# A change to a kernel

A Trainium2 kernel in Tile for eight cores. Each change is traced through the code before it is run; then its result is given, and at the end why.

## The inputs

From the reference program:

~~~python
kernel_name = 'mk_sandwich_d1_jaxref_r4_087db0'
_drawn_inputs = setup_float32
def setup_float32(seed: int=0):
    np.random.seed(seed)
    _w = jnp.asarray
    def _L0_attn_setup():
        import jax, jax.numpy as jnp
        import numpy as np
        N_EMBED = 512
        N_HEAD = 16
        HEAD_DIM = N_EMBED // N_HEAD
        def _rotate(x):
            x1, x2 = jnp.split(x, 2, axis=-1)
            return jnp.concatenate((-x2, x1), axis=-1)
        key = jax.random.key(0)
        k1, k2, k3 = jax.random.split(key, 3)
        B, T = (2, 512)
        x = jax.random.normal(k1, (B, T, N_EMBED), dtype=jnp.float32)
        w_attn = jax.random.normal(k2, ((N_HEAD + 2) * HEAD_DIM, N_EMBED), dtype=jnp.float32) * 0.02
        w_out = jax.random.normal(k3, (N_EMBED, N_EMBED), dtype=jnp.float32) * 0.02
        return {'x': x, 'w_attn': w_attn, 'w_out': w_out}
    _L0_attn_in = _L0_attn_setup()
    def _L0_ffn_setup():
        import jax, jax.numpy as jnp
        import numpy as np
        key = jax.random.key(0)
        k1, k2, k3, k4 = jax.random.split(key, 4)
        B, S, D_IN, D_OUT = (4, 1024, 512, 512)
        x = jax.random.normal(k1, (B, S, D_IN), dtype=jnp.float32)
        weight = jax.random.normal(k2, (D_OUT, D_IN), dtype=jnp.float32) * 0.02
        scale_weight = jax.random.uniform(k3, (D_OUT,), dtype=jnp.float32, minval=0.5, maxval=1.5)
        bias = jax.random.normal(k4, (D_OUT,), dtype=jnp.float32) * 0.02
        return {'x': x, 'weight': weight, 'scale_weight': scale_weight, 'bias': bias}
    _L0_ffn_in = _L0_ffn_setup()
    _d = {'L0_attn_x': _L0_attn_in['x'], 'L0_attn_w_attn': _L0_attn_in['w_attn'], 'L0_attn_w_out': _L0_attn_in['w_out'], 'L0_ffn_weight': _L0_ffn_in['weight'], 'L0_ffn_scale_weight': _L0_ffn_in['scale_weight'], 'L0_ffn_bias': _L0_ffn_in['bias']}
    _x0 = _d['L0_attn_x']
    _d['L0_attn_x'] = jax.random.normal(jax.random.fold_in(jax.random.key(0), 1), (1, 2048, 512), dtype=_x0.dtype)
    del _x0
    return _d
def setup_float32(seed=0):
    import zlib
    import numpy as np
    out = dict(_drawn_inputs(seed))
    spreads = {}
    factors = {}
    for name, (base, spread) in spreads.items():
        noise = np.random.default_rng([zlib.crc32(name.encode()), seed]).standard_normal(out[name].shape)
        drawn = base * np.exp(spread * noise) if base else spread * noise
        out[name] = jnp.asarray(drawn.astype(out[name].dtype))
    for name, factor in factors.items():
        out[name] = (out[name] * factor).astype(out[name].dtype)
    return out
def setup_inputs():
    return {k: jnp.asarray(v).astype(jnp.bfloat16) for k, v in setup_float32(0).items()}
~~~

## The kernel

This version passes the check below.

~~~python
import heapq
import numpy as np
import ml_dtypes
from concourse import mybir
import concourse.bass as bass
from concourse.libnrt import PhysicalAddress, get_dma_mask_from_physical, logical_to_physical_core_id
BF = mybir.dt.bfloat16
F32 = mybir.dt.float32
ACTF = mybir.ActivationFunctionType
ALU = mybir.AluOpType
ENG = mybir.EngineType
GROUPS = [list(range(8))]
PSUM = bass.MemoryType.PSUM
EPS = 1e-5
SCALE = 32.0 ** -0.5
CHUNKS = [(0, 0, 128), (1, 0, 64), (1, 64, 64)]
SLOW = [(0, 0, 128), (1, 0, 128)]
ALL = CHUNKS + SLOW
SAFE = 36.0
def input_shard_spec():
    return {"L0_attn_x": (None, ("core_a", "core_b", "hbm"), None)}
def _tables():
    d = 32
    pos = np.asarray(10000.0 ** ((-2.0 * np.arange(0, d, 2) - 1.0) / d), dtype=np.float32)
    ang = np.arange(2048, dtype=np.float32)[:, None] * pos[None, :]
    rot = np.concatenate((ang, ang), axis=-1)
    cos, sin = np.cos(rot), np.sin(rot)
    tab = np.stack([np.tile(cos.T, (4, 1)), np.tile(sin.T, (4, 1))])
    tab = tab.reshape(2, 128, 8, 2, 128).transpose(2, 1, 3, 0, 4).reshape(8, 128, 512)
    rm = np.zeros((128, 128), np.float32)
    for m in range(128):
        if m % 32 < 16:
            rm[m + 16, m] = -1.0
        else:
            rm[m - 16, m] = 1.0
    mats = np.concatenate([np.eye(128, dtype=np.float32), rm], axis=1)
    pair = []
    for nb in (2, 4):
        q = 128 // nb
        pair.append((np.arange(128)[:, None] % q == np.arange(128)[None, :] % q).astype(np.float32) / nb)
    bones = np.kron(np.eye(4, dtype=np.float32), np.ones((32, 32), np.float32))
    return (tab.astype(ml_dtypes.bfloat16), mats.astype(ml_dtypes.bfloat16), np.concatenate(pair, axis=1), bones.astype(ml_dtypes.bfloat16))
def kernel(tc, ins, outs):
    nc = tc.nc
    x = ins["L0_attn_x"]
    wa = ins["L0_attn_w_attn"]
    wo = ins["L0_attn_w_out"]
    wf = ins["L0_ffn_weight"]
    sw = ins["L0_ffn_scale_weight"]
    bi = ins["L0_ffn_bias"]
    out = outs[0]
    tab_np, mats_np, pair_np, bones_np = _tables()
    tab_d = nc.inline_tensor(tab_np, name="rope_tab")
    mats_d = nc.inline_tensor(mats_np, name="id_rot")
    bones_d = nc.inline_tensor(bones_np, name="bones")
    pair_d = nc.inline_tensor(pair_np, name="pairs")
    with (
        tc.tile_pool(name="sb", bufs=1) as sb,
        tc.tile_pool(name="wk", bufs=2) as wk,
        tc.tile_pool(name="ps", bufs=1, space=PSUM) as ps,
    ):
        every = sb.tile([128, 8, 320], BF, name="every")
        stats = sb.tile([128, 8, 2], F32, name="stats")
        rbs = [sb.tile([128, 8, 4 * qc], BF, name=f"rb{n}") for n, (_, _, qc) in enumerate(ALL)]
        with tc.collective(
            replica_groups=GROUPS,
            shared_outs=[every[:], stats[:]] + [rb[:] for rb in rbs],
            sems=2 + len(ALL),
        ) as cc:
            with tc.manual_schedule(engines={ENG.PE, ENG.Activation, ENG.DVE, ENG.Pool, ENG.SP}):
                _body(tc, nc, sb, wk, ps, cc, every, rbs, x, wa, wo, wf, sw, bi, out, tab_d, mats_d, pair_d, bones_d, stats)
def _body(tc, nc, sb, wk, ps, cc, every, rbs, x, wa, wo, wf, sw, bi, out, tab_d, mats_d, pair_d, bones_d, stats):
    xr = x[0]
    mats = sb.tile([128, 256], BF, name="mats")
    ident, rotm = mats[:, 0:128], mats[:, 128:256]
    xs = [sb.tile([128, 512], BF, name=f"xs{t}") for t in range(2)]
    wkv = sb.tile([64, 512], BF, name="wkv")
    wq = [sb.tile([128, 512], BF, name=f"wq{g}") for g in range(4)]
    tab = sb.tile([128, 2, 2, 128], BF, name="tab")
    pairm = sb.tile([128, 256], F32, name="pairm")
    won = sb.tile([128, 4, 512], BF, name="won")
    wfn = sb.tile([128, 4, 512], BF, name="wfn")
    swt = sb.tile([128, 4], BF, name="swt")
    ball = sb.tile([128, 512], BF, name="ball")
    ones = sb.tile([128, 32], BF, name="ones")
    nc.vector.memset(ones[:], 1.0)
    zero = sb.tile([128, 512], BF, name="zero")
    nc.vector.memset(zero[:], 0.0)
    epsc = sb.tile([128, 1], F32, name="epsc")
    nc.vector.memset(epsc[:], EPS)
    mhalf = sb.tile([128, 1], F32, name="mhalf")
    nc.vector.memset(mhalf[:], -0.5)
    mask = sb.tile([128, 2], F32, name="mask")
    for i in range(4):
        nc.vector.memset(mask[32 * i:32 * i + 32, 0:1], 1.0 - i % 2)
        nc.vector.memset(mask[32 * i:32 * i + 32, 1:2], float(i % 2))
    kz = [sb.tile([128, 16, 128], BF, name=f"kz{pr}") for pr in range(2)]
    vs = sb.tile([128, 16, 32], BF, name="vs")
    nc.sync.dma_start(out=xs[0][:], in_=xr[0:128, :])
    nc.scalar.dma_start(out=mats[:], in_=mats_d[:, :])
    nc.sync.dma_start(out=xs[1][:], in_=xr[128:256, :])
    nc.scalar.dma_start(out=wkv[:], in_=wa[512:576, :])
    nc.scalar.preload_act_table_set("natural_log_exp_and_others")
    for g in range(4):
        nc.sync.dma_start(out=wq[g][:], in_=wa[g * 128:(g + 1) * 128, :])
    pid = nc.gpsimd.partition_id()
    nc.gpsimd.dma_start(out=tab[:].rearrange("p a b c -> p (a b c)"), in_=tab_d[bass.ds(pid, 1)].rearrange("o p f -> (o p) f"))
    vpid = nc.vector.partition_id()
    nc.sync.dma_start(out=won[:], in_=wo.rearrange("(t p) i -> p t i", p=128))
    nc.sync.dma_start(out=wfn[:], in_=wf.rearrange("(t p) i -> p t i", p=128))
    nc.sync.dma_start(out=pairm[:], in_=pair_d[:, :])
    bones = sb.tile([128, 128], BF, name="bones")
    nc.sync.dma_start(out=bones[:], in_=bones_d[:, :])
    with nc.allow_non_contiguous_dma(reason="512 scale values, one per weight row"):
        nc.sync.dma_start(out=swt[:], in_=sw.rearrange("(t p) -> p t", p=128))
    nc.sync.dma_start(out=ball[:], in_=bi.rearrange("(o f) -> o f", o=1).to_broadcast([128, 512]))
    xes = {}
    for n, (t, qo, qc) in enumerate(CHUNKS):
        nb, W = 128 // qc, 4 * qc
        if nb == 1:
            xes[n] = xs[t]
            continue
        xe = sb.tile([128, W], BF, name=f"xe{n}")
        for cb in range(nb):
            nc.sync.dma_start(out=xe[cb * qc:(cb + 1) * qc, :], in_=xr[t * 128 + qo:t * 128 + qo + qc, cb * W:(cb + 1) * W])
        xes[n] = xe
    def misc(shape, dt, name):
        return ps.tile(shape, dt, name=name, tag="misc", bufs=2)
    def rsqrt_of(v, name):
        r = wk.tile([128, 1], F32, name=name)
        nc.gpsimd.tensor_tensor(r[:], v, mhalf[:], ALU.pow)
        return r
    def act_rsqrt(v, name):
        lg = wk.tile([128, 1], F32, name="lg")
        nc.scalar.activation(lg[:], v, ACTF.Ln, bias=epsc[:, 0:1])
        r = wk.tile([128, 1], F32, name=name)
        nc.scalar.activation(r[:], lg[:], ACTF.Exp, scale=-0.5)
        return r
    wqT = sb.tile([128, 4, 4, 128], BF, name="wqT")
    wkT = sb.tile([128, 4, 4, 32], BF, name="wkT")
    wvT = sb.tile([128, 4, 32], BF, name="wvT")
    xnT = sb.tile([128, 4, 256], BF, name="xnT")
    QT = sb.tile([128, 2, 4, 128], BF, name="QT")
    mine = sb.tile([128, 320], BF, name="mine")
    def ln_tile(t):
        st = wk.tile([128, 6], F32, name="st")
        nc.vector.bn_stats(st[:], xs[t][:])
        mv = sb.tile([128, 2], F32, name=f"xmv{t}")
        nc.vector.bn_aggr(mv[:], st[:])
        rs = act_rsqrt(mv[:, 1:2], "rs")
        return mv, rs
    def xn_tile(t, mv, rs):
        xn = wk.tile([128, 512], BF, name="xn")
        nc.vector.tensor_scalar(xn[:], xs[t][:], mv[:, 0:1], rs[:, 0:1], ALU.subtract, ALU.mult)
        return xn
    def spin(m, w=None):
        w = misc([128, 512], F32, "spin") if w is None else w
        for _ in range(m):
            nc.tensor.matmul(w[:], zero[:, 0:128], zero[:], start=True, stop=True)
    def xT_tile(t, xn):
        px = misc([128, 4, 128], BF, "px")
        for c in range(4):
            nc.tensor.transpose(px[:, c, :], xn[:, c * 128:(c + 1) * 128], ident)
        nc.vector.tensor_copy(xnT[:, :, t * 128:(t + 1) * 128], px[:])
    def xt(t, c):
        return xnT[:, c, t * 128:(t + 1) * 128]
    def wq_T(g, pw, eng):
        for c in range(4):
            nc.tensor.transpose(pw[:, c, :], wq[g][:, c * 128:(c + 1) * 128], ident)
        if eng:
            nc.vector.tensor_copy(wqT[:, g], pw)
        else:
            nc.scalar.copy(wqT[:, g], pw)
    def k_mm(t, kv):
        for c in range(4):
            nc.tensor.matmul(kv[:, 0:128], wkT[:, c].rearrange("p r d -> p (r d)"), xt(t, c), start=c == 0, stop=c == 3)
    def v_mm(t, kv):
        for c in range(4):
            nc.tensor.matmul(kv[:, 256:288], xt(t, c), wvT[:, c], start=c == 0, stop=c == 3)
    def k_copy(kv):
        ka = wk.tile([128, 128], BF, name="ka")
        nc.scalar.copy(ka[:], kv[:, 0:128])
        return ka
    def k_rot(t, kv, ka):
        nc.tensor.matmul(kv[:, 128:256], rotm, ka[:], start=True, stop=True)
        nc.scalar.copy(mine[:, 256 + t * 32:288 + t * 32], kv[:, 256:288])
        cos, sin = tab[:, t, 0, :], tab[:, t, 1, :]
        k1 = wk.tile([128, 128], BF, name="k1")
        k2 = wk.tile([128, 128], BF, name="k2")
        nc.vector.tensor_tensor(k1[:], ka[:], cos, ALU.mult)
        nc.vector.tensor_tensor(k2[:], kv[:, 128:256], sin, ALU.mult)
        nc.vector.tensor_tensor(mine[:, t * 128:(t + 1) * 128], k1[:], k2[:], ALU.add)
    def q_mm(t, qp, gs):
        for g in gs:
            for c in range(4):
                nc.tensor.matmul(qp[:, g * 128:(g + 1) * 128], wqT[:, g, c, :], xt(t, c), start=c == 0, stop=c == 3)
    def q_copy(qp, gs, on_act):
        n = len(gs)
        qa = wk.tile([128, n, 128], BF, name="qa")
        src = qp[:, gs[0] * 128:(gs[-1] + 1) * 128].rearrange("p (g q) -> p g q", g=n)
        if on_act:
            nc.scalar.copy(qa[:], src)
        else:
            nc.vector.tensor_copy(qa[:], src)
        return qa
    def q_rot(t, qr, qa, gs):
        n = len(gs)
        qr = qr[:, gs[0] * 128:(gs[-1] + 1) * 128]
        nc.tensor.matmul(qr, rotm, qa[:].rearrange("p g q -> p (g q)"), start=True, stop=True)
        q1 = wk.tile([128, n, 128], BF, name="q1")
        q2 = wk.tile([128, n, 128], BF, name="q2")
        cb = tab[:, t, 0, :].unsqueeze(1).to_broadcast([128, n, 128])
        sbc = tab[:, t, 1, :].unsqueeze(1).to_broadcast([128, n, 128])
        nc.vector.tensor_tensor(q1[:], qa[:], cb, ALU.mult)
        nc.vector.tensor_tensor(q2[:], qr.rearrange("p (g q) -> p g q", g=n), sbc, ALU.mult)
        nc.vector.tensor_tensor(QT[:, t, gs[0]:gs[-1] + 1, :], q1[:], q2[:], ALU.add)
    def kT(kb, pr, ii):
        return kz[pr][64 * ii:64 * ii + 64, kb, :]
    def vv(kb):
        return vs[:, kb, :]
    def spread(j, src):
        kk = src[:, 0:256].rearrange("p (b k) -> p b k", b=2)
        for pr in range(2):
            nc.vector.tensor_scalar(kz[pr][:, 2 * j:2 * j + 2, :], kk, mask[:, pr:pr + 1], None, ALU.mult)
        nc.vector.tensor_copy(vs[:, 2 * j:2 * j + 2, :], src[:, 256:320].rearrange("p (b d) -> p b d", b=2))
    bankA = ps.tile([128, 512], F32, name="bankA", tag="bankA", bufs=1)
    bankB = ps.tile([128, 512], F32, name="bankB", tag="bankB", bufs=1)
    spin(7)
    l0 = ln_tile(0)
    pk = misc([128, 4, 64], BF, "pk")
    for c in range(4):
        nc.tensor.transpose(pk[:, c, :], wkv[:, c * 128:(c + 1) * 128], ident[0:64, 0:64])
    nc.scalar.copy(wkT[:], pk[:, :, 0:32].unsqueeze(2).to_broadcast([128, 4, 4, 32]))
    nc.scalar.copy(wvT[:], pk[:, :, 32:64])
    l1 = ln_tile(1)
    xn0 = xn_tile(0, *l0)
    pw0 = ps.tile([128, 2, 4, 256], BF, name="pw0", tag="sc", bufs=2)
    wq_T(0, pw0[:, 0, :, 0:128], 0)
    pw1 = ps.tile([128, 2, 4, 256], BF, name="pw1", tag="sc", bufs=2)
    wq_T(1, pw1[:, 0, :, 0:128], 0)
    xT_tile(0, xn0)
    spin(1, bankB)
    xn1 = xn_tile(1, *l1)
    k_mm(0, bankA)
    v_mm(0, bankA)
    ka0 = k_copy(bankA)
    spin(1, bankB)
    xT_tile(1, xn1)
    k_rot(0, bankA, ka0)
    spin(1, bankB)
    k_mm(1, bankB)
    v_mm(1, bankB)
    ka1 = k_copy(bankB)
    pw2 = misc([128, 4, 128], BF, "pw")
    wq_T(2, pw2[:], 1)
    qpA = ps.tile([128, 2, 512], F32, name="qpA", tag="sc", bufs=2)
    q_mm(0, qpA[:, 0], (0, 1))
    k_rot(1, bankB, ka1)
    inc = cc.remote_dma_broadcast_einops(every[:], mine[:], remote_sem=cc.sems[0], repeat="R p f -> S p R f")
    cc.wait_inc(cc.sems[0], inc, acquire=[every[:]])
    pw3 = misc([128, 4, 128], BF, "pw")
    wq_T(3, pw3[:], 1)
    qa0 = q_copy(qpA[:, 0], (0, 1), True)
    qpB = ps.tile([128, 2, 512], F32, name="qpB", tag="sc", bufs=2)
    q_mm(0, qpB[:, 0], (2, 3))
    q_rot(0, qpA[:, 1], qa0, (0, 1))
    qb0 = q_copy(qpB[:, 0], (2, 3), True)
    q_mm(1, bankA, (0, 1))
    q_rot(0, qpB[:, 1], qb0, (2, 3))
    spread(0, mine)
    q_mm(1, bankA, (2, 3))
    spin(2, bankB)
    qa1 = q_copy(bankA, (0, 1, 2, 3), True)
    def q_tile1():
        qr = misc([128, 512], F32, "qr1")
        q_rot(1, qr, qa1, (0, 1, 2, 3))
        yield 1
    def spread_rest():
        for j in range(1, 8):
            spread(j, every[:, bass.ds((vpid + j) & 7, 1), :].rearrange("p o f -> p (o f)"))
            if j > 1:
                yield 3
    woT = sb.tile([128, 4, 512], BF, name="woT")
    wfT = sb.tile([128, 4, 512], BF, name="wfT")
    bc = sb.tile([128, 512], F32, name="bc")
    preps = {}
    def prep_bias():
        st = wk.tile([128, 6], F32, name="wst")
        nc.vector.bn_stats(st[:], ball[:])
        mv = wk.tile([128, 2], F32, name="wmv")
        nc.vector.bn_aggr(mv[:], st[:])
        nc.vector.tensor_scalar(bc[:], ball[:], mv[:, 0:1], None, ALU.subtract)
        yield 1
    def prep_weights():
        for src, dst in ((won, woT), (wfn, wfT)):
            if src is wfn:
                for t in range(4):
                    nc.gpsimd.tensor_scalar(wfn[:, t], wfn[:, t], swt[:, t:t + 1], None, ALU.mult)
            for c in range(4):
                pw = misc([128, 4, 128], BF, "pw2")
                for t in range(4):
                    nc.tensor.transpose(pw[:, t, :], src[:, t, c * 128:(c + 1) * 128], ident)
                flat = pw[:].rearrange("p t o -> p (t o)")
                st = wk.tile([128, 6], F32, name="wst")
                nc.vector.bn_stats(st[:], flat)
                mv = wk.tile([128, 2], F32, name="wmv")
                nc.vector.bn_aggr(mv[:], st[:])
                nc.vector.tensor_scalar(dst[:, c], flat, mv[:, 0:1], None, ALU.subtract)
                yield 3
    def pair(nb):
        return pairm[:, (nb // 2 - 1) * 128:(nb // 2) * 128]
    def prep_group(n):
        t, qo, qc = ALL[n]
        nb, W = 128 // qc, 4 * qc
        xc0 = sb.tile([128, W], F32, name=f"xc0_{n}")
        if nb == 1:
            mean = l0[0] if t == 0 else l1[0]
            nc.vector.tensor_scalar(xc0[:], xs[t][:], mean[:, 0:1], None, ALU.subtract)
            preps[n] = xc0, mean, bc
            return
        mean = sb.tile([128, 1], F32, name=f"mean{n}")
        bl = sb.tile([128, W], F32, name=f"bl{n}")
        for cb in range(nb):
            p = slice(cb * qc, (cb + 1) * qc)
            nc.gpsimd.tensor_copy(bl[p, :], bc[p, cb * W:(cb + 1) * W])
        st = wk.tile([128, 6], F32, name="wst")
        nc.vector.bn_stats(st[:], xes[n][:])
        mv = wk.tile([128, 2], F32, name="wmv")
        nc.vector.bn_aggr(mv[:], st[:])
        yield 2
        pm = misc([128, 1], F32, "pm")
        nc.tensor.matmul(pm[:], pair(nb), mv[:, 0:1], start=True, stop=True)
        nc.vector.tensor_copy(mean[:], pm[:])
        nc.vector.tensor_scalar(xc0[:], xes[n][:], mean[:, 0:1], None, ALU.subtract)
        preps[n] = xc0, mean, bl
    def inv_rms(v, qc, name, psum=False, tail=False):
        nb, W = 128 // qc, 4 * qc
        acc = wk.tile([128, 1], F32, name="ssq")
        if psum and not tail:
            st = wk.tile([128, 6], F32, name="est")
            nc.vector.bn_stats(st[:], v)
            mv = wk.tile([128, 2], F32, name="emv")
            nc.vector.bn_aggr(mv[:], st[:])
            nc.vector.tensor_scalar(acc[:], mv[:, 0:1], mv[:, 0:1], mv[:, 1:2], ALU.mult, ALU.add)
        elif psum:
            jk = wk.tile([128, W], F32, name="jk")
            nc.scalar.activation(jk[:], v, ACTF.Square, scale=float(W) ** -0.5, accum_out=acc[:])
        else:
            jk = wk.tile([128, W], F32, name="jk")
            nc.vector.scalar_tensor_tensor(jk[:], v, 1.0 / W, v, ALU.mult, ALU.mult, accum_out=acc[:])
        return acc, name
    def finish_rms(h, nb, tail=False):
        acc, name = h
        src = acc
        if nb > 1:
            src = misc([128, 1], F32, "pm")
            nc.tensor.matmul(src[:], pair(nb), acc[:], start=True, stop=True)
        if tail:
            return act_rsqrt(src[:], name)
        ve = wk.tile([128, 1], F32, name="eve")
        nc.vector.tensor_scalar_add(ve[:], src[:], EPS)
        return rsqrt_of(ve[:], name)
    ats = {}
    def banks(c):
        N = 4 * CHUNKS[c][2]
        if N == 512:
            return bankA[:, 0:N], bankB[:, 0:N]
        b = bankA if c % 2 else bankB
        return b[:, 0:N], b[:, N:2 * N]
    def clear(c):
        N = 4 * CHUNKS[c][2]
        b = bankA if c % 2 else bankB
        for i in range(4):
            nc.tensor.matmul(b[32 * i:32 * i + 32, 0:2 * N], zero[:, 0:32], zero[:, 0:2 * N], start=True, stop=False, tile_position=(0, 32 * i))
    def normalize(c):
        qc = CHUNKS[c][2]
        N = 4 * qc
        ats[c] = sb.tile([128, 4, qc], BF, name=f"at{c}")
        pv, sm = banks(c)
        if N == 512:
            pe = sb.tile([128, N], F32, name="pe")
            se = sb.tile([128, N], F32, name="se")
            nc.vector.tensor_copy(pe[:], pv)
            nc.vector.tensor_copy(se[:], sm)
            pv, sm = pe[:], se[:]
        rc = wk.tile([128, N], F32, name="rc")
        if c == len(CHUNKS) - 1:
            lg = wk.tile([128, N], F32, name="lgs")
            nc.scalar.activation(lg[:], sm, ACTF.Ln)
            nc.scalar.activation(rc[:], lg[:], ACTF.Exp, scale=-1.0)
        else:
            nc.vector.reciprocal(rc[:], sm)
        nc.vector.tensor_tensor(ats[c][:].rearrange("p g q -> p (g q)"), pv, rc[:], ALU.mult)
    def epilogue(n):
        t, qo, qc = ALL[n]
        nb, W = 128 // qc, 4 * qc
        at = ats[n]
        tail = n == len(CHUNKS) - 1
        xc0, mean, bl = preps[n]
        def room(shape, dt, name):
            if tail:
                return ps.tile(shape, dt, name=name, tag="sc", bufs=2)
            return misc(shape, dt, name)
        y = room([128, W], F32, "y")
        for g in range(4):
            for cb in range(nb):
                p = slice(cb * qc, (cb + 1) * qc)
                nc.tensor.matmul(y[p, :], at[:, g, :], woT[:, g, cb * W:(cb + 1) * W], start=g == 0, stop=g == 3)
            if not tail and g < 3 and (nb == 1 or g == 1):
                yield 1
        h = inv_rms(y[:], qc, "r1", psum=True, tail=tail)
        yield 2
        r1 = finish_rms(h, nb, tail)
        xc = wk.tile([128, W], BF, name="xc")
        nc.vector.scalar_tensor_tensor(xc[:], y[:], r1[:, 0:1], xc0[:], ALU.mult, ALU.add)
        h = inv_rms(xc[:], qc, "r2")
        yield 3
        J = W // 128
        pt = room([128, J, 128], BF, "pxt")
        for j in range(J):
            nc.tensor.transpose(pt[:, j, :], xc[:, j * 128:(j + 1) * 128], ident)
        xcT = wk.tile([128, J, 128], BF, name="xcT")
        nc.vector.tensor_copy(xcT[:], pt[:])
        yield 1
        r2 = finish_rms(h, nb, tail)
        x1 = wk.tile([128, W], F32, name="x1")
        nc.vector.tensor_scalar(x1[:], xc[:], mean[:, 0:1], None, ALU.add)
        z = room([128, W], F32, "z")
        for c in range(4):
            ci, j = divmod(c, J)
            for cb in range(nb):
                p = slice(cb * qc, (cb + 1) * qc)
                nc.tensor.matmul(z[p, :], xcT[:, j, ci * qc:(ci + 1) * qc], wfT[:, c, cb * W:(cb + 1) * W], start=c == 0, stop=c == 3)
            if not tail and c < 3 and (nb == 1 or c == 1):
                yield 1
        zt = wk.tile([128, W], F32, name="zt")
        nc.vector.scalar_tensor_tensor(zt[:], z[:], r2[:, 0:1], bl[:], ALU.mult, ALU.add)
        h = inv_rms(zt[:], qc, "r3")
        yield 3
        r3 = finish_rms(h, nb, tail)
        ot = sb.tile([128, W], BF, name=f"ot{n}")
        nc.vector.scalar_tensor_tensor(ot[:], zt[:], r3[:, 0:1], x1[:], ALU.mult, ALU.add)
        send(n, ot)
    def send(n, ot):
        t, qo, qc = ALL[n]
        nb, W = 128 // qc, 4 * qc
        rb = rbs[n]
        sem = cc.sems[2 + n]
        orow = out[0].rearrange("(r q) d -> q r d", r=8)
        q0 = t * 128 + qo
        if n >= len(CHUNKS):
            inc = cc.remote_dma_broadcast_einops(rb[:], ot[:], remote_sem=sem, repeat="R p f -> S p R f")
            cc.wait_inc(sem, inc, acquire=[rb[:]])
            nc.gpsimd.dma_start(out=orow[q0:q0 + qc], in_=rb[:])
            return
        for arm in tc.SwitchCoreId([ENG.Pool, ENG.SP], n=128):
            r = arm.logical % 8
            root = logical_to_physical_core_id(arm.logical - r, arm.node_id_4)
            if r:
                pa = PhysicalAddress.from_phys(root, node_id=arm.node_id_4)
                cc.remote_dma(
                    rb[:, r, :], ot[:], remote_sem=sem, pid=pa.pnc, routing_id=pa.rid,
                    dma_engine_mask=get_dma_mask_from_physical(arm.pa.phys, root),
                )
            else:
                cc.wait_entry_barrier(synchronizes=[rb[:]])
                tot = 0
                for rr in range(1, 8):
                    src = logical_to_physical_core_id(arm.logical + rr, arm.node_id_4)
                    tot += bin(get_dma_mask_from_physical(src, root)).count("1")
                ov = orow[q0:q0 + qc].rearrange("q r (cb f) -> cb q r f", cb=nb)
                for cb in range(nb):
                    nc.sync.dma_start(out=ov[cb, :, 0, :], in_=ot[cb * qc:(cb + 1) * qc, :])
                cc.wait_inc(sem, tot, acquire=[rb[:]])
                for cb in range(nb):
                    nc.sync.dma_start(out=ov[cb, :, 1:8, :], in_=rb[cb * qc:(cb + 1) * qc, 1:8, :])
    flag = sb.tile([1, 1], mybir.dt.int32, name="flag")
    AX = mybir.AxisListType.X
    def bound():
        st = sb.tile([128, 2], F32, name="st_mine")
        m2 = sb.tile([128, 2], F32, name="st_q")
        identf = sb.tile([128, 128], F32, name="identf")
        nc.gpsimd.tensor_copy(identf[:], ident)
        jobs = (
            (mine[:, 0:256], st[:, 1:2], 256),
            (QT[:, 0].rearrange("p g q -> p (g q)"), m2[:, 0:1], 512),
            (QT[:, 1].rearrange("p g q -> p (g q)"), m2[:, 1:2], 512),
        )
        for src, dst, n in jobs:
            sq = wk.tile([128, 512], BF, name="sq")
            nc.gpsimd.tensor_tensor(sq[:, 0:n], src, src, ALU.mult)
            yield 5
            pn = misc([128, 512], F32, "pn")
            nc.tensor.matmul(pn[:, 0:n], bones[:], sq[:, 0:n], start=True, stop=True)
            nc.vector.reduce_max(dst, pn[:, 0:n], AX)
        nc.vector.tensor_tensor(st[:, 0:1], m2[:, 0:1], m2[:, 1:2], ALU.max)
        inc = cc.remote_dma_broadcast_einops(stats[:], st[:], remote_sem=cc.sems[1], repeat="R p f -> S p R f")
        cc.wait_inc(cc.sems[1], inc, acquire=[stats[:]])
        yield 20
        mx = sb.tile([128, 2], F32, name="st_max")
        nc.vector.reduce_max(mx[:], stats[:].rearrange("p r c -> p c r"), AX)
        pr = sb.tile([128, 1], F32, name="st_prod")
        nc.vector.tensor_tensor(pr[:], mx[:, 0:1], mx[:, 1:2], ALU.mult)
        yield 2
        pb = misc([1, 128], F32, "pb")
        nc.tensor.matmul(pb[:], pr[:], identf[:], start=True, stop=True)
        worst = sb.tile([1, 1], F32, name="worst")
        nc.vector.reduce_max(worst[:], pb[:], AX)
        nc.vector.tensor_scalar(flag[:], worst[:], (SAFE / SCALE) ** 2, None, ALU.is_le)
    def slow_head(t, g, i, at):
        p = slice(32 * i, 32 * i + 32)
        ss = [ps.tile([128, 2, 512], F32, name="ss", tag="sc", bufs=2) for _ in range(2)]
        mx = wk.tile([128, 3], F32, name="smx")
        P = wk.tile([128, 2, 1024], BF, name="sP")
        sums = wk.tile([128, 4], F32, name="ssum")
        for h in range(2):
            for j in range(2):
                kb = 8 * h + 4 * j
                nc.tensor.matmul(
                    ss[h][:, j, :], QT[p, t, g, :], kz[i % 2][p, kb:kb + 4, :].rearrange("p b k -> p (b k)"),
                    start=True, stop=True, tile_position=(32 * i, 0),
                )
            nc.vector.reduce_max(mx[:, h:h + 1], ss[h][:].rearrange("p j k -> p (j k)"), AX)
        nc.vector.tensor_scalar(mx[:, 2:3], mx[:, 0:1], mx[:, 1:2], -SCALE, ALU.max, ALU.mult)
        for h in range(2):
            nc.scalar.activation(
                P[:, h, :], ss[h][:].rearrange("p j k -> p (j k)"), ACTF.Exp, bias=mx[:, 2:3], scale=SCALE,
                accum_out=sums[:, h:h + 1],
            )
        nc.vector.tensor_tensor(sums[:, 2:3], sums[:, 0:1], sums[:, 1:2], ALU.add)
        nc.vector.reciprocal(sums[:, 3:4], sums[:, 2:3])
        nc.vector.tensor_scalar(P[:], P[:], sums[:, 3:4], None, ALU.mult)
        pT = wk.tile([128, 16, 128], BF, name="sPT")
        for b in range(4):
            tr = misc([128, 4, 128], BF, "str")
            for c in range(4):
                kb = 4 * b + c
                nc.tensor.transpose(tr[:, c, :], P[:, kb // 8, (kb % 8) * 128:(kb % 8 + 1) * 128], ident)
            nc.vector.tensor_copy(pT[:, 4 * b:4 * b + 4, :], tr[:])
        o = misc([128, 128], F32, "so")
        for kb in range(16):
            nc.tensor.matmul(o[p, :], vs[:, kb, :], pT[:, kb, :], start=kb == 0, stop=kb == 15, tile_position=(0, 32 * i))
        nc.vector.tensor_copy(at[p, g, :], o[p, :])
    def slow_path():
        for t in range(2):
            n = len(CHUNKS) + t
            ats[n] = sb.tile([128, 4, 128], BF, name=f"at{n}")
            for g in range(4):
                for i in range(4):
                    slow_head(t, g, i, ats[n])
            for _ in prep_group(n):
                pass
            for _ in epilogue(n):
                pass
    stream = []
    for n, (t, qo, qc) in enumerate(CHUNKS):
        nk = 128 // qc
        for kg in range(16 // nk):
            for pr in range(2):
                stream.append((n, kg, pr, kg == 16 // nk - 1 and pr == 1))
    def scores(k):
        n, kg, pr, _ = stream[k]
        t, qo, qc = CHUNKS[n]
        N, nk = 4 * qc, 128 // qc
        s = ps.tile([128, 2, 512], F32, name="s", tag="sc", bufs=2)
        for kk in range(nk):
            for ii in range(2):
                nc.tensor.matmul(
                    s[:, ii, kk * N:(kk + 1) * N],
                    kT(kg * nk + kk, pr, ii),
                    QT[64 * ii:64 * ii + 64, t, :, qo:qo + qc],
                    start=True, stop=True,
                )
        return s
    U = len(stream)
    def gather(n, k, pt, which):
        _, kg, pr, _ = stream[k]
        qc = CHUNKS[n][2]
        N, nk = 4 * qc, 128 // qc
        for kk in range(nk):
            for ii in range(2):
                i = pr + 2 * ii
                kb = kg * nk + kk
                acc = banks(n)[which]
                yield (acc[32 * i:32 * i + 32], ones[:] if which else vv(kb), pt[:, ii, kk * N:(kk + 1) * N], i, kb == 0 and n == 0, kb == 15 and (n == 0 or which == (0 if k == U - 1 else 1)))
    def accumulate(*lists):
        lists = [list(v) for v in lists]
        for j in range(max(len(v) for v in lists)):
            for v in lists:
                for dst, w, p, i, first, end in v[j // 2 * 2:j // 2 * 2 + 2] if j % 2 == 0 else ():
                    nc.tensor.matmul(dst, w, p, start=first, stop=end, tile_position=(0, 32 * i))
    def finish(c, k):
        normalize(c)
        start_bg(k + {512: 7, 256: 3, 128: 2}[4 * CHUNKS[c][2]], epilogue(c))
    heap = []
    seq = [0]
    def run_bg(k):
        while heap and heap[0][0] <= k:
            due, _, g = heapq.heappop(heap)
            d = next(g, None)
            if d is not None:
                seq[0] += 1
                heapq.heappush(heap, (max(due, k) + d, seq[0], g))
    def start_bg(k, g):
        seq[0] += 1
        heapq.heappush(heap, (k, seq[0], g))
    sr = spread_rest()
    next(sr)
    start_bg(0, sr)
    start_bg(1, q_tile1())
    start_bg(5, bound())
    start_bg(6, prep_weights())
    start_bg(8, prep_bias())
    start_bg(20, prep_group(0))
    start_bg(24, prep_group(1))
    start_bg(40, prep_group(2))
    U = len(stream)
    held = None
    sq = {0: scores(0), 1: scores(1)}
    for k in range(U):
        n, kg, pr, last = stream[k]
        s = sq.pop(k)
        pt = wk.tile([128, 2, 512], BF, name="pt", bufs=4)
        nc.scalar.activation(pt[:], s[:], ACTF.Exp, scale=SCALE)
        if k + 2 < U:
            sq[k + 2] = scores(k + 2)
        if held and held[0] != n:
            accumulate(gather(*held, 1))
            finish(held[0], k)
            held = None
        if kg == 0 and pr == 0 and n:
            clear(n)
        if k == U - 1:
            accumulate(gather(*held, 1), gather(n, k, pt, 1))
            accumulate(gather(n, k, pt, 0))
        else:
            accumulate(gather(n, k, pt, 0), gather(*held, 1) if held else ())
        held = (n, k, pt)
        run_bg(k)
    finish(held[0], U)
    engines = [ENG.PE, ENG.Activation, ENG.DVE, ENG.Pool]
    ok = nc.values_load(flag[0:1, 0:1], engines=engines, min_val=0, max_val=1)
    while heap:
        run_bg(heap[0][0])
    with tc.If(ok == 0, preferred_fallthrough_block=False):
        slow_path()
~~~

## The check

Each version is built for the chip and then run in the instruction-level simulator with its race detector on. The run must end, and the outputs must be finite and agree with the reference within bounds. A version can fail by a data race, a semaphore race, a deadlock, NaN or inf, wrong values, a read of memory that it has not written, or a refusal by the build. The simulator fills memory that was never written with NaN and refuses most reads of bytes that still belong to an earlier tile. Tile gives a tile its slot at its first write; tiles of one tag take their slots in the order in which the code first writes them, while other ready work may be reordered; a deadlock over slots is found when the kernel is built.

## Change 1, to the kernel above

~~~diff
--- before.py
+++ after.py
@@ -61,15 +61,16 @@
     ):
         every = sb.tile([128, 8, 320], BF, name="every")
         stats = sb.tile([128, 8, 2], F32, name="stats")
+        fold = sb.tile([128, 8, 256], BF, name="fold")
         rbs = [sb.tile([128, 8, 4 * qc], BF, name=f"rb{n}") for n, (_, _, qc) in enumerate(ALL)]
         with tc.collective(
             replica_groups=GROUPS,
-            shared_outs=[every[:], stats[:]] + [rb[:] for rb in rbs],
-            sems=2 + len(ALL),
+            shared_outs=[every[:], stats[:], fold[:]] + [rb[:] for rb in rbs],
+            sems=3 + len(ALL),
         ) as cc:
             with tc.manual_schedule(engines={ENG.PE, ENG.Activation, ENG.DVE, ENG.Pool, ENG.SP}):
-                _body(tc, nc, sb, wk, ps, cc, every, rbs, x, wa, wo, wf, sw, bi, out, tab_d, mats_d, pair_d, bones_d, stats)
-def _body(tc, nc, sb, wk, ps, cc, every, rbs, x, wa, wo, wf, sw, bi, out, tab_d, mats_d, pair_d, bones_d, stats):
+                _body(tc, nc, sb, wk, ps, cc, every, rbs, x, wa, wo, wf, sw, bi, out, tab_d, mats_d, pair_d, bones_d, stats, fold)
+def _body(tc, nc, sb, wk, ps, cc, every, rbs, x, wa, wo, wf, sw, bi, out, tab_d, mats_d, pair_d, bones_d, stats, fold):
     xr = x[0]
     mats = sb.tile([128, 256], BF, name="mats")
     ident, rotm = mats[:, 0:128], mats[:, 128:256]
@@ -391,6 +392,123 @@
         else:
             nc.vector.reciprocal(rc[:], sm)
         nc.vector.tensor_tensor(ats[c][:].rearrange("p g q -> p (g q)"), pv, rc[:], ALU.mult)
+    onesd = sb.tile([128, 128], BF, name="onesd")
+    tailc = {}
+    def prep_fold():
+        nc.gpsimd.memset(onesd[:], 1.0 / 512)
+        wfm = sb.tile([128, 4, 64], BF, name="wfm")
+        nc.vector.tensor_copy(wfm[:], wfT[:, :, bass.ds(vpid * 64, 64)])
+        yield 1
+        cs = misc([128, 64], F32, "cs")
+        for c in range(4):
+            nc.tensor.matmul(cs[:], onesd[:], wfm[:, c, :], start=c == 0, stop=c == 3)
+        wfc = sb.tile([128, 4, 64], BF, name="wfc")
+        nc.vector.tensor_tensor(wfc[:], wfm[:], cs[:].unsqueeze(1).to_broadcast([128, 4, 64]), ALU.subtract)
+        yield 2
+        mp = misc([128, 4, 64], F32, "mp")
+        for ic in range(4):
+            for mt in range(4):
+                nc.tensor.matmul(mp[:, ic, :], won[:, mt, ic * 128:(ic + 1) * 128], wfc[:, mt, :], start=mt == 0, stop=mt == 3)
+            if ic < 3:
+                yield 1
+        mc = sb.tile([128, 256], BF, name="mc")
+        nc.vector.tensor_copy(mc[:], mp[:].rearrange("p i o -> p (i o)"))
+        sem = cc.sems[2 + len(ALL)]
+        inc = cc.remote_dma_broadcast_einops(fold[:], mc[:], remote_sem=sem, repeat="R p f -> S p R f")
+        cc.wait_inc(sem, inc, acquire=[fold[:]])
+    def prep_tail(n):
+        t, qo, qc = CHUNKS[n]
+        nb, W = 128 // qc, 4 * qc
+        rs = l1[1]
+        std = sb.tile([128, 1], F32, name="std")
+        for cb in range(nb):
+            nc.vector.reciprocal(std[cb * qc:(cb + 1) * qc, :], rs[qo:qo + qc, :])
+        xp = misc([128, W], F32, "xp")
+        for c in range(4):
+            for cb in range(nb):
+                p = slice(cb * qc, (cb + 1) * qc)
+                nc.tensor.matmul(
+                    xp[p, :], xnT[:, c, t * 128 + qo:t * 128 + qo + qc], wfT[:, c, cb * W:(cb + 1) * W],
+                    start=c == 0, stop=c == 3,
+                )
+            if c == 1:
+                yield 1
+        xw = sb.tile([128, W], F32, name="xw")
+        nc.vector.tensor_scalar(xw[:], xp[:], std[:, 0:1], None, ALU.mult)
+        yield 1
+        xc0, _, bl = preps[n]
+        s4 = sb.tile([128, 4], F32, name="s4")
+        for j, (a, f, c) in enumerate(((xc0, 1.0, xc0), (xw, 1.0, xw), (xw, 2.0, bl), (bl, 1.0, bl))):
+            jk = wk.tile([128, W], F32, name="jk")
+            nc.vector.scalar_tensor_tensor(jk[:], a[:], f / W, c[:], ALU.mult, ALU.mult, accum_out=s4[:, j:j + 1])
+            yield 1
+        pm = misc([128, 4], F32, "pm")
+        nc.tensor.matmul(pm[:], pair(nb), s4[:], start=True, stop=True)
+        c4 = sb.tile([128, 4], F32, name="c4")
+        nc.vector.tensor_copy(c4[:], pm[:])
+        tailc[n] = xw, c4
+    def last_epilogue(n):
+        t, qo, qc = CHUNKS[n]
+        nb, W = 128 // qc, 4 * qc
+        at = ats[n]
+        xc0, _, bl = preps[n]
+        xw, c4 = tailc[n]
+        y = ps.tile([128, W], F32, name="y", tag="sc", bufs=2)
+        gg = ps.tile([128, W], F32, name="gg", tag="sc", bufs=2)
+        for g in range(4):
+            for cb in range(nb):
+                p = slice(cb * qc, (cb + 1) * qc)
+                nc.tensor.matmul(y[p, :], at[:, g, :], woT[:, g, cb * W:(cb + 1) * W], start=g == 0, stop=g == 3)
+        for g in range(4):
+            for cb in range(nb):
+                p = slice(cb * qc, (cb + 1) * qc)
+                w = fold[:, 4 * cb:4 * cb + 4, g * 64:(g + 1) * 64]
+                nc.tensor.matmul(gg[p, :], at[:, g, :], w, start=g == 0, stop=g == 3)
+        sy = wk.tile([128, 2], F32, name="sy")
+        sg = wk.tile([128, 3], F32, name="sg")
+        def dot(a, f, c, dst):
+            jk = wk.tile([128, W], F32, name="jk")
+            nc.vector.scalar_tensor_tensor(jk[:], a, f / W, c, ALU.mult, ALU.mult, accum_out=dst)
+        def square(a, dst):
+            jk = wk.tile([128, W], F32, name="jka")
+            nc.scalar.activation(jk[:], a, ACTF.Square, scale=float(W) ** -0.5, accum_out=dst)
+        def horner(name, a, r, b):
+            o = wk.tile([128, 1], F32, name=name)
+            nc.vector.tensor_scalar(o[:], a, r[:, 0:1], b, ALU.mult, ALU.add)
+            return o
+        square(y[:], sy[:, 0:1])
+        dot(y[:], 2.0, xc0[:], sy[:, 1:2])
+        p1 = misc([128, 2], F32, "pm")
+        nc.tensor.matmul(p1[:], pair(nb), sy[:], start=True, stop=True)
+        square(gg[:], sg[:, 0:1])
+        dot(gg[:], 2.0, xw[:], sg[:, 1:2])
+        r1 = act_rsqrt(p1[:, 0:1], "r1")
+        c1 = wk.tile([128, 2], F32, name="c1")
+        nc.vector.tensor_copy(c1[:], p1[:])
+        dot(gg[:], 2.0, bl[:], sg[:, 2:3])
+        p2 = misc([128, 3], F32, "pm")
+        nc.tensor.matmul(p2[:], pair(nb), sg[:], start=True, stop=True)
+        h1 = horner("h1", c1[:, 0:1], r1, c1[:, 1:2])
+        h2 = horner("h2", h1[:], r1, c4[:, 0:1])
+        r2 = act_rsqrt(h2[:], "r2")
+        z0 = wk.tile([128, W], F32, name="z0")
+        nc.vector.scalar_tensor_tensor(z0[:], gg[:], r1[:, 0:1], xw[:], ALU.mult, ALU.add)
+        c2 = wk.tile([128, 3], F32, name="c2")
+        nc.vector.tensor_copy(c2[:], p2[:])
+        h3 = horner("h3", c2[:, 0:1], r1, c2[:, 1:2])
+        h4 = horner("h4", h3[:], r1, c4[:, 1:2])
+        h5 = horner("h5", c2[:, 2:3], r1, c4[:, 2:3])
+        h6 = horner("h6", h4[:], r2, h5[:])
+        h7 = horner("h7", h6[:], r2, c4[:, 3:4])
+        r3 = act_rsqrt(h7[:], "r3")
+        zt = wk.tile([128, W], F32, name="zt")
+        nc.vector.scalar_tensor_tensor(zt[:], z0[:], r2[:, 0:1], bl[:], ALU.mult, ALU.add)
+        x1 = wk.tile([128, W], F32, name="x1")
+        nc.vector.scalar_tensor_tensor(x1[:], y[:], r1[:, 0:1], xes[n][:], ALU.mult, ALU.add)
+        ot = sb.tile([128, W], BF, name=f"ot{n}")
+        nc.vector.scalar_tensor_tensor(ot[:], zt[:], r3[:, 0:1], x1[:], ALU.mult, ALU.add)
+        send(n, ot)
+        yield 1
     def epilogue(n):
         t, qo, qc = ALL[n]
         nb, W = 128 // qc, 4 * qc
@@ -591,7 +709,7 @@
                     nc.tensor.matmul(dst, w, p, start=first, stop=end, tile_position=(0, 32 * i))
     def finish(c, k):
         normalize(c)
-        start_bg(k + {512: 7, 256: 3, 128: 2}[4 * CHUNKS[c][2]], epilogue(c))
+        start_bg(k + {512: 7, 256: 3, 128: 2}[4 * CHUNKS[c][2]], last_epilogue(c) if c == len(CHUNKS) - 1 else epilogue(c))
     heap = []
     seq = [0]
     def run_bg(k):
@@ -613,7 +731,9 @@
     start_bg(8, prep_bias())
     start_bg(20, prep_group(0))
     start_bg(24, prep_group(1))
-    start_bg(40, prep_group(2))
+    start_bg(30, prep_fold())
+    start_bg(36, prep_group(2))
+    start_bg(41, prep_tail(2))
     U = len(stream)
     held = None
     sq = {0: scores(0), 1: scores(1)}
~~~

### Trace

**Step 1. The diff by hunk.**
- Setup: new shared tile `fold` [128, 8, 256] BF (4096 bytes per partition), added to `shared_outs`; `sems=3 + len(ALL)`, so 8 semaphores, indices 0 to 7.
- `prep_fold`: tiles `onesd`, `wfm`, `wfc`, `mc`; misc PSUM tiles `cs` and `mp`; a dynamic slice of `wfT`; a broadcast on `cc.sems[7]`.
- `prep_tail`: `std`, `xw`, `s4`, `c4`; misc tiles `xp` (held over a yield) and `pm`.
- `last_epilogue`: `y` and `gg` in tag sc, two `pm` tiles in misc.
- `finish`: chunk 2 takes `last_epilogue`.
- Schedule: `prep_fold` at 30, `prep_group(2)` moved from 40 to 36, `prep_tail(2)` at 41.

**Step 2. Semaphore and shared tile.** `sem = cc.sems[2 + len(ALL)]` is index 7. Stats uses 1, sends use 2 to 6, `every` uses 0. Index 7 has a single user, and 8 exist. Each core broadcasts `mc` before its own wait, so waiting cores do not withhold a send. `fold` has no local writer and is read only after `acquire=[fold[:]]`.

**Step 3. Are the weights complete when `prep_fold` starts?** `prep_weights` starts at 6 and does `yield 3` after each of eight chunks: k = 6, 9, ..., 27. The last `wfT[:, 3]` is emitted at 27, three trips before 30. `won` is never scaled; only `wfn` is. The slice `vpid * 64` runs from 0 to 448 and ends at 512.

**Step 4. Is the folded matrix right?** `cs` sums all 512 rows with weight 1/512 and broadcasts to every partition, so `wfc` is `wfT` less its column mean. `won[:, mt, ic*128...]` as stationary gives wo transposed times `wfc`, which equals centred `woT` times `wfT`. Core R supplies columns 64R to 64R+63; `fold[:, 4 * cb:4 * cb + 4, g * 64:(g + 1) * 64]` yields the 256 columns of block `cb`, for input chunk g. Shapes agree: 4 × 64 = 256 = W.

In `mp` four groups share one bank, each with `start`, but every group ends before the next begins. A start clears bits and not data (the Trainium skill, PSUM page), so finished columns survive.

**Step 5. The algebra of the tail.** `h2` is r1²E[y²] + 2r1E[y·xc0] + E[xc0²], matching c4 column 0. `h4` is the same for `z0 = gg*r1 + xw`; `h5` holds the doubled cross term with `bl`; `h7` adds E[bl²]. `xw` is `xnT` times `wfT` multiplied by `std`, the reciprocal of `rs`, which restores x minus its mean. `rs` has two slots and two tiles of that name, so `l1[1]` still stands. The formulas close.

**Step 6. Operands.** `onesd` is an SBUF memset on GpSimd. `wfc` reads one PSUM input, `cs`, and one SBUF input. `std[0:64]` from `rs[64:128]` has one SBUF input. `xp` writes 64-partition halves with 64-column weights; the two halves lie in different quadrants, so their open groups do not clear each other's bits. No illegal operand appears.

**Step 7. The misc tag, two slots: who holds one when?** `def misc` gives `bufs=2`. First `mp`: `prep_fold` runs at 30, 31, then 33 to 36 for ic 0 to 3. In that span `prep_group(1)` has already finished at 26, `bound` is asleep until 40, and `epilogue(0)` starts only at 39. `prep_group(2)` runs its first part at 36 and asks for `pm` at 38, after `mp` is copied out. That span is safe.

**Step 8. The span from 39.** The stream has 32 + 16 + 16 = 64 entries, so chunk 1 begins at k = 32. `finish(0, 32)` starts `epilogue(0)` at 32 + 7 = 39. Chunk 0 has nb = 1, so it yields after g = 0, 1, 2: g0 at 39, g1 at 40, g2 at 41, g3 at 42. `y` therefore occupies one misc slot from 39 and is not read out before its g3 matmul at 42 (`xc`, its last reader, comes at 44).

`prep_tail(2)` starts at 41. It emits `xp` for c = 0 and 1, then `if c == 1: yield 1`. The remaining matmuls and the only reader, `xw`, come at 42. After trip 41 both misc slots hold unfinished tiles, `y` and `xp`.

**Step 9. Does a third misc tile come before either is finished?** `bound` starts at 5; its three `yield 5` put it at 10, 15, 20; then `yield 20` gives 40 and `yield 2` gives 42. At 42 it does `pb = misc([1, 128], F32, "pb")` and a matmul into it.

The order within k = 42 follows `(due, seq)`. `bound` was pushed during `run_bg(40)`; `prep_tail` and `epilogue(0)` were both pushed during `run_bg(41)`, with larger numbers. So `bound` is popped first, and the `pb` matmul is written in the code ahead of the c = 2, 3 matmuls of `xp` and the g3 matmul of `y`.

`pb` needs a slot at its first write. One slot is freed only by the reader of `xp`, which needs PE matmuls written after `pb`; the other only by readers of `y`, which need g3, also after `pb`. If PE keeps the written order, as `tc.manual_schedule(engines={ENG.PE, ...})` indicates by name, PE waits on `pb` and everything that could free a slot stands behind it: a cycle.

**Step 10. Did the earlier schedule have this?** Before, `prep_group(2)` started at 40 and wanted `pm` at 42, but `pm` is written and read within one segment. With `y` in one slot, `pb` and `pm` took turns in the other. The new element is `xp`, held over a yield exactly while `y` is also held.

**Step 11. Could the scheduler escape?** If PE work already ready were allowed past `pb`, the rest of `xp` could be issued and a slot freed. The body of `manual_schedule` is not printed, so this is the remaining doubt.

**Step 12. The rest, briefly.** At 47 `pt` is copied out before `pm` is asked for. From 48 `z` holds one slot and `epilogue(1)` takes the other at 51. `last_epilogue` starts at 66, after the other epilogues end by 62, and its `y` and `gg` fill the two sc slots once the score tiles are consumed. `SwitchCoreId` in `send` is unchanged.

**Step 13. Weighing.** Arithmetic, semaphore 7, readiness of weights and operands all close. One fault stands: at k = 42 three misc tiles are needed at once, with the third ahead of the PE instructions that would release the first two. The forecast is a slot deadlock found at build, with the freedom of the PE order as the main uncertainty.

Verdict before the run: it deadlocks (chance of passing: 17 in 100).

### Result

The version deadlocked.

~~~text
concourse.bass_interp.DeadlockException: Deadlock detected!
Tile pb_1042 (needed by I-1043, InstMatmult from kernel.py::624) is waiting for a slot of tag 'misc' of pool 'ps' (bufs=2); all of that tag's slots are held by xp_1021, y_981.
If the tiles on a line above must be live at the same time, raise bufs= for their tag or give some of them another tag.
Core 0, ins I-1045, InstTensorReduce from kernel.py::626 deadlocked waiting for instruction I-1043, InstMatmult from kernel.py::624 to complete in instruction I-1045
Core 0, ins I-1046, InstTensorScalarPtr from kernel.py::627 deadlocked waiting for instruction I-1045, InstTensorReduce from kernel.py::626 to complete in instruction I-1046
Core 0, ins I-1047, InstMatmult from kernel.py::430 deadlocked waiting for instruction I-1043, InstMatmult from kernel.py::624 to start in instruction I-1047
Core 0, ins I-1048, InstMatmult from kernel.py::430 deadlocked waiting for instruction I-1047, InstMatmult from kernel.py::430 to start in instruction I-1048
Core 0, ins I-1049, InstMatmult from kernel.py::430 deadlocked waiting for instruction I-1048, InstMatmult from kernel.py::430 to start in instruction I-1049
Core 0, ins I-1052, InstTensorScalarPtr from kernel.py::437 deadlocked waiting for instruction I-1050, InstMatmult from kernel.py::430 to complete in instruction I-1052
Core 0, ins I-1052, InstTensorScalarPtr from kernel.py::437 deadlocked waiting for instructio
~~~

## Trying a fix

Step 9 already found this fault: the message's `pb_1042`, needed by matmul I-1043 at line 624, waits for a `misc` slot while `xp_1021` and `y_981` hold both. I-1047, an `xp` matmul at line 430, stands behind I-1043, and I-1052 at line 437 is the `xw` read that would free `xp`. The printed text is cut there. `start_bg(41, prep_tail(2))` set it off; starting after trip 42 separates them.

~~~diff
--- before.py
+++ after.py
@@ -734,5 +734,5 @@
     start_bg(30, prep_fold())
     start_bg(36, prep_group(2))
-    start_bg(41, prep_tail(2))
+    start_bg(43, prep_tail(2))
     U = len(stream)
     held = None
~~~

At 42 only `y` and `pb` need `misc`, and `bound` then ends. `xp` is filled at 43 and 44 beside `y`, whose last reader comes at 44. The later `pm` moves to 49, where `z` holds only one slot; `epilogue(1)` asks at 51 and `last_epilogue` needs `c4` at 66. No count or space changes. The remaining risk is a hidden fault in the folded tail, the extra broadcast or its rounding, none of which has yet run to the end. Chance of passing: 82 in 100.

The patched version passed the check.

The pass confirms that with `prep_tail(2)` started at 43 no slot deadlock remains and the outputs agree with the reference; the patched version was not run on a chip. The patch cures the fault for the check: `xp` is first written only after `bound` has finished with `pb`. It gives up only the two-trip earlier start of `prep_tail(2)` and leaves the change whole. The semaphore, the fold and the tail algebra passed together, and none was tested alone. One number above is wrong: `finish(held[0], U)` puts `last_epilogue` at 64 + 3 = 67, not 66, which leaves the order after `c4` unchanged.

## Why change 1 failed

The deciding rule comes from the check's text: a tile takes its slot at its first write, and tiles of one tag are first written in the written order. The message adds that PE keeps its written order here, so nothing behind a blocked first write can release a slot. Before the change, every `misc` tile held across a `yield` in these trips belonged to `epilogue(0)`, which left one slot to take turns in.

On a chip. The build stops while the instructions are being ordered, so no program exists and nothing reaches a chip.

The trace in hindsight. Steps 8 and 9 decided it and hold: the trips recount as 39 to 42 for the matmuls of `y`, 41 and 42 for `xp`, and 10, 15, 20, 40, 42 for `bound`, and the heap order puts `pb` first. Step 9 took the fixed PE order from the name `manual_schedule`, whose body is not printed. Step 11 left that as the open doubt, and the message's PE matmuls, each waiting for the one before it to start, settle it. Step 12 is wrong in one number: `last_epilogue` starts at 67, not 66; nothing turns on it. The pass of the patched version agrees with the trace on arithmetic, semaphore 7 and the weights. No second fault showed.

To carry over. When a background generator gains a PSUM tile that stays unread across a `yield`, list by trip and heap order every holder of that tag, and check that, while every slot is held, no new tile of the tag is first written ahead of work on the same in-order engine that is needed to release one.
